# A change to a kernel

A Trainium2 kernel in raw Bass. Each change is traced through the code before it is run; then its result is given, and at the end why.

## The inputs

From the reference program:

~~~python
kernel_name = 'mk_adaln_d1_jaxref_r8_867e32'
_drawn_inputs = setup_inputs
def setup_inputs(seed: int=0):
    np.random.seed(seed)
    _w = jnp.asarray
    def _L0_attn_setup():
        import jax, jax.numpy as jnp
        import numpy as np
        import math
        D_MODEL = 128
        NUM_HEADS = 16
        D_K = D_MODEL // NUM_HEADS
        B, S = (2, 256)
        def _linear_weight(key, out_f, in_f):
            return jax.random.normal(key, (out_f, in_f), jnp.float32) * math.sqrt(2.0 / in_f)
        key = jax.random.key(seed)
        ks = jax.random.split(key, 5)
        x = jax.random.normal(ks[0], (B, S, D_MODEL), jnp.float32)
        return {'x': x, 'Wq': _linear_weight(ks[1], D_MODEL, D_MODEL), 'bq': jnp.zeros((D_MODEL,), jnp.float32), 'Wk': _linear_weight(ks[2], D_MODEL, D_MODEL), 'bk': jnp.zeros((D_MODEL,), jnp.float32), 'Wv': _linear_weight(ks[3], D_MODEL, D_MODEL), 'bv': jnp.zeros((D_MODEL,), jnp.float32), 'Wo': _linear_weight(ks[4], D_MODEL, D_MODEL), 'bo': jnp.zeros((D_MODEL,), jnp.float32)}
    _L0_attn_in = _L0_attn_setup()
    def _L0_ffn_setup():
        import jax, jax.numpy as jnp
        import numpy as np
        B, T, E = (2, 256, 128)
        NEXP, TOPK, INTER = (8, 2, 176)
        key = jax.random.key(seed)
        ks = jax.random.split(key, 5)
        s = 0.02
        return {'x': jax.random.normal(ks[0], (B, T, E), dtype=jnp.float32), 'gate_w': jax.random.normal(ks[1], (NEXP, E), dtype=jnp.float32) * s, 'wg': jax.random.normal(ks[2], (NEXP, INTER, E), dtype=jnp.float32) * s, 'wu': jax.random.normal(ks[3], (NEXP, INTER, E), dtype=jnp.float32) * s, 'wd': jax.random.normal(ks[4], (NEXP, E, INTER), dtype=jnp.float32) * s}
    _L0_ffn_in = _L0_ffn_setup()
    _L0_c = _w((lambda *s: np.random.randn(*s).astype(np.float32) * 0.05)(16, 128))
    _L0_wmod = _w((lambda *s: np.random.randn(*s).astype(np.float32) * 0.05)(128, 6 * 128) * 128 ** (-0.5))
    _d = {'L0_attn_x': _L0_attn_in['x'], 'L0_attn_Wq': _L0_attn_in['Wq'], 'L0_attn_bq': _L0_attn_in['bq'], 'L0_attn_Wk': _L0_attn_in['Wk'], 'L0_attn_bk': _L0_attn_in['bk'], 'L0_attn_Wv': _L0_attn_in['Wv'], 'L0_attn_bv': _L0_attn_in['bv'], 'L0_attn_Wo': _L0_attn_in['Wo'], 'L0_attn_bo': _L0_attn_in['bo'], 'L0_ffn_gate_w': _L0_ffn_in['gate_w'], 'L0_ffn_wg': _L0_ffn_in['wg'], 'L0_ffn_wu': _L0_ffn_in['wu'], 'L0_ffn_wd': _L0_ffn_in['wd'], 'L0_c': _L0_c, 'L0_wmod': _L0_wmod}
    _x0 = _d['L0_attn_x']
    _d['L0_attn_x'] = jax.random.normal(jax.random.fold_in(jax.random.key(seed), 1), (16, 512, 128), dtype=_x0.dtype)
    del _x0
    return _d
def setup_inputs(seed=0):
    import zlib
    import numpy as np
    out = dict(_drawn_inputs(seed))
    spreads = {'L0_attn_bq': (0.0, 0.687),
     'L0_attn_bk': (0.0, 0.8),
     'L0_attn_bv': (0.0, 0.1),
     'L0_attn_bo': (0.0, 0.327)}
    factors = {'L0_ffn_gate_w': 8.0, 'L0_ffn_wg': 8.0, 'L0_ffn_wu': 8.0, 'L0_ffn_wd': 8.0}
    for name, (base, spread) in spreads.items():
        noise = np.random.default_rng([zlib.crc32(name.encode()), seed]).standard_normal(out[name].shape)
        drawn = base * np.exp(spread * noise) if base else spread * noise
        out[name] = jnp.asarray(drawn.astype(out[name].dtype))
    for name, factor in factors.items():
        out[name] = (out[name] * factor).astype(out[name].dtype)
    return out
~~~

## The kernel

This version passes the check below. Parts that the changes do not touch are left out, as marked.

~~~python
import math
from contextlib import ExitStack
import concourse.bass as bass
import numpy as np
from concourse import mybir
F32 = mybir.dt.float32
BF16 = mybir.dt.bfloat16
I32 = mybir.dt.int32
U32 = mybir.dt.uint32
ALU = mybir.AluOpType
ACT = mybir.ActivationFunctionType
AX = mybir.AxisListType
P = 128
NB, S, D = 16, 512, 128
NH, DK = 16, 8
NE, INTER = 8, 176
QT = S // P
# ... lines 18 to 21 left out
EPS = 1e-5
SCALE = 1.0 / math.sqrt(DK)
PAIRS = NH // 2
# ... lines 25 to 27 left out
TERMS = 6
SIDE = 64
STACK = TERMS * DK
SHIFT = SIDE - 2
# ... lines 32 to 38 left out
STEPS = NH * QT // 2
# ... lines 40 to 48 left out
BLANKS = 2 * NSB * NE
# ... lines 50 to 57 left out
ROW_C, ROW_S, ROW_KEEP, ROW_AT, ROW_BASE, ROW_G = (sum((D, D, 1, 1, NE)[:i]) for i in range(6))
ROW_N = ROW_G + D
MAP_TILE, MAP_TRI, MAP_THR, MAP_FILL, MAP_N = (sum((TILES, NE * NE, FULL, NSB * NE)[:i]) for i in range(5))
MAP_STEPS = 14
ROOT_SEED = float(0x5F3759DF)
LATE = ([(NB, k) for k in range(GROUP, NH)] + [(NB + 1, 2), None, None, None, (NB + 1, 3), None]
        + [(NB + 1, k) for k in range(6, 12)] + [None, (NB + 2, 2)])
# ... lines 65 to 71 stand in the diff
    assert f(n + 4) - f(n + 2) == f(n + 2) - f(n)
    return d * (f(n + 2) - f(n)) + f(n)
def wait(eng, sem, f, n, d):
    v = lin(f, n, d)
    if not isinstance(v, int) or v > 0:
        eng.wait_ge(sem, v)
def batch_of(n, d):
    return n if d is None else d * 2 + n
def along(eng, sem, f, q, d):
    v = f(q) if d is None else d * (f(q + 1) - f(q)) + f(q)
# ... lines 82 to 99 left out
def adaln_block(nc, x, Wq, bq, Wk, bk, Wv, bv, Wo, bo, gate_w, wg, wu, wd, c, wmod,
                ident_c, tri_c, rank_c, slots_c, map_c, place_c, out):
    with ExitStack() as ctx:
        def sb(name, shape, dt=F32):
            return ctx.enter_context(nc.sbuf_tensor(name, shape, dt))
        def sem(name):
            return ctx.enter_context(nc.semaphore(name))
        q_parts_d = nc.dram_tensor("q_parts_d", [NB, TERMS, P, S], BF16, kind="Internal").ap()
        k_parts_d = nc.dram_tensor("k_parts_d", [NB, TERMS, P, S], BF16, kind="Internal").ap()
# ... lines 109 to 119 left out
        place = sb("place", [P, 2 * QT + BLANKS])
# ... lines 121 to 151 left out
        q_st = [sb(f"q_st{i}", [P, PAIRS, S], BF16) for i in range(2)]
        k_st = [sb(f"k_st{i}", [P, PAIRS, S], BF16) for i in range(2)]
# ... lines 154 to 169 left out
        o_s = [sb(f"o_s{i}", [P, QT, GROUP, DK + 1]) for i in range(2)]
        o_rs = [sb(f"o_rs{i}", [P, QT, GROUP]) for i in range(2)]
        o_n = sb("o_n", [P, QT, NH, DK])
        o_t = sb("o_t", [P, S])
        z = sb("z", [P, S])
        x_r = sb("x_r", [P, QT, D])
        prm_t = sb("prm_t", [P, PRM])
# ... lines 177 to 183 stand in the diff
        route = sb("route", [P, 5, QT, NE])
        chosen = sb("chosen", [P, 2, QT, NE])
        top = sb("top", [P, 4, QT])
        odds = sb("odds", [P, 3, QT])
        either = sb("either", [P, QT, NE], BF16)
        before = sb("before", [P, NE], BF16)
# ... lines 190 to 216 left out
        def stack(st):
            return st[:, :, :].rearrange("p j s -> p (j s)").bitcast(F32)
        x_in = [stack((q_st[0], k_st[0])[i % 2])[:, XW * (i // 2):XW * (i // 2 + 1)] for i in range(SLOTS)]
        part = parts(map_area[:, :])
        tile_row = part(NPAIR * PADDED)[0:1].bitcast(I32).rearrange("p (q m) -> p q m", m=PADDED)
        tile_expert = part(NPAIR * PADDED)[0:1].bitcast(I32).rearrange("p (q m) -> p q m", m=PADDED)
        fill_row = part(NSB * NE)[0:1].bitcast(I32)
# ... lines 224 to 232 left out
        y_last = y_last + [stack((q_st[1], k_st[1])[i // 2])[:, 2 * S * (i % 2):2 * S * (i % 2 + 1)] for i in range(SBB - len(y_last))]
# ... lines 234 to 239 left out
        x_all_loaded = [sem(f"x_all_loaded{i}") for i in range(4)]
        ffn_loaded = sem("ffn_loaded")
        c_ready = sem("c_ready")
        setup_filled = sem("setup_filled")
        setup_drained = sem("setup_drained")
        fills_done = sem("fills_done")
# ... lines 246 to 251 stand in the diff
        prm_stored = sem("prm_stored")
        xa_loaded = sem("xa_loaded")
        xn_ready = sem("xn_ready")
        misc_filled = sem("misc_filled")
        misc_drained = sem("misc_drained")
        pool_step = sem("pool_step")
        split_ready = sem("split_ready")
        parts_stored = [sem(f"{kind}_parts_stored") for kind in "qk"]
        stack_ready = sem("stack_ready")
# ... lines 261 to 265 left out
        st_ready = sem("st_ready")
        exps_done = sem("exps_done")
        pv_ready = sem("pv_ready")
        pv_taken = sem("pv_taken")
        o_rs_ready = sem("o_rs_ready")
        o_ready = sem("o_ready")
        xr_loaded = sem("xr_loaded")
        x1_stats = sem("x1_stats")
        stats_ready = sem("stats_ready")
        x1_stored = sem("x1_stored")
# ... lines 276 to 282 stand in the diff
        odds_ready = sem("odds_ready")
        scattered = sem("scattered")
        place_step = sem("place_step")
        rows_ready = sem("rows_ready")
        counts_summed = sem("counts_summed")
        counts_taken = sem("counts_taken")
        map_step = sem("map_step")
# ... lines 290 to 319 left out
        def gated(eng, y, gate):
            y, n = y.rearrange("p (t d) -> p t d", d=D), y.shape[1] // D
            return eng.tensor_tensor(y, y, gate.unsqueeze(1).to_broadcast([P, n, D]), ALU.mult)
        LAST_BY_POOL = (1, 4)
        def last_sum(eng, i):
            y = y_last[i][:, 0:S]
            eng.wait_ge(last_loaded[i], 48)
            eng.tensor_tensor(y, y, y_last[i][:, S:2 * S], ALU.add).then_inc(last_step[i], 1)
# ... lines 328 to 331 left out
            eng.tensor_tensor(y, y, x1_last[i], ALU.add).then_inc(last_step[i], 1)
        @block.sync
        def _(sp):
# ... lines 335 to 356 left out
            load_const(place[:, :], place_c, more_loaded)
# ... lines 358 to 365 left out
            for i in range(2):
                for side in range(2):
                    r0 = SIDE * side + SHIFT
                    sp.dma_start(k_st[i][r0:r0 + 2, :, :], ones_rows.unsqueeze(1).to_broadcast([2, PAIRS, S])
                                 ).then_inc(ones_stacked, 16)
            def store_prm(batches):
                sp.dma_start(prm_d.rearrange("b p k -> p b k")[:, batches], prm[:, batches, :]).then_inc(prm_stored, 16)
            def load_x_a(n, d):
# ... lines 374 to 379 stand in the diff
                b = batch_of(n, d)
                sp.dma_start(x_r[:, :, :], x[b].rearrange("(t p) d -> p t d", p=P)).then_inc(xr_loaded, 16)
                sp.dma_start(prm_t[:, :], prm_d[b]).then_inc(xr_loaded, 16)
            def stack_shift(b, g, d):
                wait(sp, shift_ready, lambda b: NG * b + g + 1, b, d)
                for part, rows in enumerate((shift_h, shift_l)):
                    sp.dma_start(q_st[b % 2][SHIFT + part:SIDE + SHIFT + part + 1:SIDE, 2 * g:2 * g + 2, :],
                                 rows[g % 2][:, :]).then_inc(shift_stacked, 16)
            def store_parts(i, n, d):
                b = batch_of(n, d)
                parts, dram = ((q_parts, q_parts_d), (k_parts, k_parts_d))[i]
                wait(sp, split_ready, lambda n: 2 * n + i + 1, n, d)
# ... lines 392 to 408 stand in the diff
                sp.dma_start(x1_d[b].rearrange("(t p) d -> p t d", p=P), x1_s[:, :, :]).then_inc(x1_stored, 16)
            def load_row(n, d):
                wait(sp, place_step, lambda n: PLACE_STEPS * (n - 1), n, d)
                b = batch_of(n, d)
                sp.dma_start(row[n % 2][:, :], row_d[bass.ds(b, 1), 0:ROW_G].to_broadcast([P, ROW_G])
                             ).then_inc(row_loaded[n % 2], 16)
            def values(table, high):
                return nc.values_load_multi_w_load_instructions(
                    table, engines=[mybir.EngineType.SP], min_val=0, max_val=high,
                    skip_runtime_bounds_check_because="a place within its expert's region, or behind its last row")[1]
            def fill(i):
                sp.wait_ge(map_step, MAP_STEPS * i + 2)
                for e in range(0, NE, 4):
                    n = NE * i + e
# ... lines 423 to 435 stand in the diff
                    load_x_r(b - 1, d)
                if 0 <= b < NB:
                    stack_shift(b, 2, d)
                if 0 <= b < NB:
                    stack_shift(b, 3, d)
                if 0 <= b - 1 < NB:
# ... lines 442 to 447 left out
                if b + 2 < NB:
                    store_parts(0, b + 2, d)
            sp.wait_ge(prm_ready, 2)
            store_prm(slice(0, EARLY))
            store_parts(0, 0, None)
# ... lines 453 to 477 left out
            def results(n, d, v):
                return ys_d[bass.ds(n * S + v * NB * S if d is None else d * (2 * S) + (n * S + v * NB * S), S), :
# ... lines 480 to 482 left out
            def load_sums(j, q, d):
                along(sp, out_stored[j], lambda q: 16 * (q - LAG), q, d)
                n = 2 * (q - LAG) + j
                b = n if d is None else d * 2 + n
# ... lines 487 to 489 left out
                sp.dma_start(gate_l[j], row_d[bass.ds(b, 1), ROW_G:ROW_N].to_broadcast([P, D])).then_inc(sums_loaded[j], 16)
            def store_out(j, q, d):
                along(sp, sum_step[j], lambda q: 6 * (q - LAG + 1), q, d)
                n = 2 * (q - LAG) + j
                b = n if d is None else d * 2 + n
                sp.dma_start(out[b].rearrange("(t p) d -> p t d", p=P), by_tile(y_sum[j][:, 0:S])).then_inc(out_stored[j], 16)
            def pair(q, d=None):
                for m in range(PAIR):
# ... lines 498 to 505 left out
                    if q >= LAG and m in LOAD_AT:
                        load_sums(LOAD_AT.index(m), q, d)
                    if q >= LAG and m >= PAIR - 2:
                        store_out(m - (PAIR - 2), q, d)
            def rows_of(q, m, d):
                place_q = slice(q, q + 1) if d is None else bass.ds(d + q, 1)
                return values(tile_row[:, place_q, m:m + 4].rearrange("p q m -> p (q m)"), X_ROWS - P)
            LOAD_AT = [SLOTS - AHEAD, SLOTS - AHEAD + 1]
            STORE_X1_AT = divmod(LATE.index((NB, 10)) + 2, PAIR)
# ... lines 515 to 534 left out
            sp.dma_start(gate_last.rearrange("p (b d) -> p b d", d=D),
                         row_d[NB - SBB:NB, ROW_G:ROW_N].unsqueeze(0).to_broadcast([P, SBB, D])).then_inc(gates_loaded, 16)
# ... lines 537 to 554 left out
        def _(pe):
# ... lines 556 to 586 left out
            def misc_step(kind, n, g, d):
# ... lines 588 to 618 left out
                elif kind == "h2T":
                    wait(pe, h2_ready, lambda n: n + 1, n, d)
# ... lines 621 to 629 left out
                elif kind == "where":
                    wait(pe, route_step, lambda n: ROUTE_STEPS * n + 12, n, d)
                    wait(pe, place_step, lambda n: PLACE_STEPS * n, n, d)
                    pe.matmul(misc[:, 0:QT * NE], trib[:, :], either[:, :, :].rearrange("p t e -> p (t e)"), start=True, stop=False)
                    for t in range(QT - 1):
                        pe.matmul(misc[:, NE * (t + 1):QT * NE], onesb[:, :],
                                  either[:, t:t + 1, :].to_broadcast([P, QT - 1 - t, NE]), start=False, stop=False)
                    mm = pe.matmul(misc[:, 0:QT * NE], onesb[:, :], before[:, :].unsqueeze(1).to_broadcast([P, QT, NE]),
# ... lines 638 to 647 left out
            def slot(b, k, d=None):
# ... lines 649 to 652 left out
                    for half in range(2):
                        t, step = 2 * (hh % 2) + half, 2 * k + half
                        if looks:
                            if k == 8 and half == 0:
                                wait(pe, stack_ready, lambda b: 16 * STACK_DMAS * (b + 2), b, d)
                            wait(pe, maxes_done, lambda b: STEPS * b + step + AHEAD_STEPS - 1, b, d)
                            for side in range(2):
                                rows = slice(SIDE * side, SIDE * side + SHIFT)
                                mm = pe.matmul(ps[:, 2 * half + side, :], q_st[bs % 2][rows, js, P * t:P * (t + 1)],
                                               k_st[bs % 2][rows, js, :], start=True, stop=True)
                            mm.then_inc(scores_ready, 1)
                        if exps:
                            if hh == 0 and half == 0:
                                wait(pe, shift_stacked, lambda b: 32 * (NG * b + g + 1), b, d)
                            wait(pe, exps_done, lambda b: STEPS * b + step, b, d)
                            for side in range(2):
                                rows = slice(SIDE * side, SIDE * side + SHIFT + 2)
                                mm = pe.matmul(ps[:, 2 * EXP_AREA + side, :], k_st[b % 2][rows, j, P * t:P * (t + 1)],
                                               q_st[b % 2][rows, j, :], start=True, stop=True)
                            mm.then_inc(st_ready, 1)
# ... lines 673 to 713 left out
            pe.wait_ge(exps_done, STEPS * NB)
# ... lines 715 to 741 left out
            def pair(q, d=None):
                experts = {}
                def read_experts(m, back=0):
                    place_q = slice(q - back, q - back + 1) if d is None else bass.ds(d + (q - back), 1)
                    experts.update(zip(range(m - back * PAIR, min(m + 4, PAIR) - back * PAIR), nc.values_load_multi_w_load_instructions(
                        tile_expert[:, place_q, m:m + 4].rearrange("p q m -> p (q m)"),
                        engines=[mybir.EngineType.PE], min_val=0, max_val=NE - 1,
                        skip_runtime_bounds_check_because="a count of at most NE experts, limited to NE - 1")[1]))
# ... lines 750 to 782 left out
        def _(act):
            act.wait_ge(consts_loaded, 16 * N_CONSTS)
            act.activation(c_silu[:, :], c_nat[:, :], ACT.Silu).then_inc(c_ready, 1)
            act.copy(b_perm[:, :].rearrange("p (h e j) -> p j h e", h=2, e=DK),
                     b_nat[0:2, :].rearrange("p (j h e) -> p j h e", h=2, e=DK)).then_inc(c_ready, 1)
            act.wait_ge(setup_filled, SETUP_W + 1)
            bank = ps[:, SETUP_W % 2, :]
            for i in range(2):
                act.copy(w_t[:, i, :].rearrange("p (h e j) -> p j h e", h=2, e=DK),
                         bank[:, P * i:P * (i + 1)].rearrange("p (j h e) -> p j h e", h=2, e=DK))
# ... lines 793 to 822 left out
            def misc_drain(kind, n, d):
# ... lines 824 to 830 left out
                elif kind == "v":
                    wait(act, pv_ready, lambda n: NG * (n - 1), n, d)
                    ins = act.copy(v_aug[n % 2][:, :, :, 0:DK], misc.rearrange("p (t h e) -> p t h e", t=QT, e=DK))
# ... lines 834 to 841 left out
            def group_drain(kind, n, g, d):
# ... lines 843 to 846 left out
                else:
                    wait(act, o_ready, lambda n: NG * n + g - 1, n, d)
                    ins = act.copy(o_s[g % 2][:, :, :, :],
                                   misc.rearrange("p (t i e) -> p t i e", t=QT, i=GROUP)[:, :, :, 0:DK + 1])
                ins.then_inc(misc_drained, 1)
            def slot(b, k, d=None):
                    g, hh = divmod(k, GROUP)
                    s = NG * b + g
                    for half in range(2):
                        t, step = 2 * (hh % 2) + half, 2 * k + half
                        if 0 <= s < NS:
                            pair_at = 2 * (hh // 2)
                            wait(act, st_ready, lambda b: STEPS * b + step + 1, b, d)
# ... lines 860 to 871 left out
                    if k == 10 and 0 <= b - 2 < NB:
                        wait(act, route_step, lambda b: ROUTE_STEPS * (b - 2) + 14, b, d)
                        wait(act, place_step, lambda b: PLACE_STEPS * (b - 2), b, d)
# ... lines 875 to 921 left out
        def _(dve):
# ... lines 923 to 927 left out
            def inverse_root(step, v, y, t):
                step(dve.tensor_scalar(y.bitcast(I32), v.bitcast(I32), -0.5, ROOT_SEED, ALU.mult, ALU.add))
                for _ in range(3):
                    step(dve.scalar_tensor_tensor(t, y, -0.5, y, ALU.mult, ALU.mult))
                    step(dve.tensor_tensor(t, t, v, ALU.mult))
                    step(dve.scalar_tensor_tensor(y, t, 1.5, y, ALU.add, ALU.mult))
            settled(dve.memset(before[:, :], 0.0))
            def moments(quarters):
# ... lines 936 to 945 left out
                settled(dve.tensor_scalar(rs4[:, 0, tiles], mv[:, tiles, 1], EPS, None, ALU.add))
                inverse_root(settled, rs4[:, 0, tiles], rs4[:, 1, tiles], rs4[:, 2, tiles])
                rstd = rs4[:, 1, tiles].rearrange("p (b t) -> p b t", t=QT)
                settled(dve.tensor_copy(prm[:, batches, RSTD:RSTD + QT], rstd))
                return dve.scalar_tensor_tensor(prm[:, batches, NMR:NMR + QT],
                                                mv[:, tiles, 0].rearrange("p (b t) -> p b t", t=QT), -1.0, rstd, ALU.mult, ALU.mult)
            def away_from_zero(gate, scratch, to):
                sign, size, neg = scratch
                settled(dve.tensor_scalar(sign, gate, 0.0, 2.0, ALU.is_ge, ALU.mult))
                settled(dve.tensor_scalar(sign, sign, -1.0, None, ALU.add))
                settled(dve.tensor_scalar(neg, gate, -1.0, None, ALU.mult))
                settled(dve.tensor_tensor(size, neg, gate, ALU.max))
                settled(dve.tensor_scalar(size, size, 0.25, None, ALU.max))
                return dve.tensor_tensor(to, sign, size, ALU.mult)
# ... lines 960 to 962 left out
            dve.tensor_scalar(prm[:, :, CA], mod[:, 1, :], 1.0, None, ALU.add).then_inc(prm_ready, 1)
            settled(away_from_zero(mod[:, 2, :], (gtmp[:, i, :] for i in range(3)), prm[:, :, GA]))
            dve.tensor_scalar(prm[:, :, GABO], prm[:, :, GA], bias[:, 3:4], None, ALU.mult).then_inc(prm_ready, 1)
# ... lines 966 to 968 left out
            settled(dve.tensor_scalar(row_s[:, ROW_C:ROW_C + D], mod_r[:, 1, :], 1.0, None, ALU.add))
            away_from_zero(mod_r[:, 2, :], (gtmp_r[:, i, :] for i in range(3)), row_s[:, ROW_G:ROW_N]).then_inc(prm_ready, 1)
            dve.wait_ge(more_loaded, 16 * N_MORE)
            def invert_sums(n, g, d):
                wait(dve, misc_drained, lambda n: at["o", NG * n + g] + 1, n, d)
                wait(dve, o_ready, lambda n: NG * n + g - 1, n, d)
                dve.reciprocal(o_rs[g % 2][:, :, :], o_s[g % 2][:, :, :, DK]).then_inc(o_rs_ready, 1)
            def take_x1(n, d):
# ... lines 977 to 979 left out
                wait(dve, h2_ready, lambda n: n, n, d)
                dve.tensor_tensor(x1_s[:, :, :].rearrange("p t d -> p (t d)"), misc,
                                  x_r[:, :, :].rearrange("p t d -> p (t d)"), ALU.add).then_inc(misc_drained, 1)
            def wide(v):
                return v.unsqueeze(2).to_broadcast([P, QT, NE])
            def router_step(i, n, d):
# ... lines 986 to 988 left out
                if 2 <= i <= 14:
                    wait(dve, route_step, lambda n: ROUTE_STEPS * n + i - 1, n, d)
                if i == 0:
                    wait(dve, misc_filled, lambda n: at["score", n] + 1, n, d)
                    wait(dve, route_step, lambda n: ROUTE_STEPS * n, n, d)
                    dve.tensor_copy(scores.rearrange("p t e -> p (t e)"), misc[:, 0:QT * NE]).then_inc(misc_drained, 1)
                elif i == 18:
                    wait(dve, misc_filled, lambda n: at["where", n] + 1, n, d)
                    wait(dve, row_loaded[n % 2], lambda n: 16 * (n // 2 + 1), n, d)
                    dve.tensor_tensor(place_all, misc[:, 0:QT * NE].rearrange("p (t e) -> p t e", e=NE),
                                      row[n % 2][:, ROW_BASE:ROW_G].unsqueeze(1).to_broadcast([P, QT, NE]), ALU.add
                                      ).then_inc(misc_drained, 1)
                else:
# ... lines 1002 to 1007 left out
                    elif i in (3, 9):
                        ins = dve.tensor_tensor(tmp, eq, rank[:, :, :], ALU.mult)
                    elif i in (4, 10):
                        ins = dve.tensor_reduce(first_rank, tmp, AX.X, ALU.max)
                    elif i in (5, 11):
                        if i == 5:
                            wait(dve, place_step, lambda n: PLACE_STEPS * n, n, d)
                        ins = dve.tensor_tensor(one_hot if i == 5 else two_hot, tmp, wide(first_rank), ALU.is_equal)
                    elif i == 6:
                        ins = dve.scalar_tensor_tensor(left, one_hot, -3.0e38, scores, ALU.mult, ALU.add)
                    elif i == 12:
                        ins = dve.tensor_tensor(either[:, :, :], one_hot, two_hot, ALU.add)
                    elif i == 13:
                        ins = dve.tensor_reduce(chosen_n[:, :], either[:, :, :].rearrange("p t e -> p e t"), AX.X, ALU.add)
                    elif i == 14:
                        ins = dve.tensor_tensor(margin, second, best, ALU.subtract)
                    elif i == 15:
                        ins = dve.tensor_copy(chosen_all[:, batch_of(n, d) if d is None else bass.ds(batch_of(n, d), 1), :],
                                              chosen_n[:, :])
                    elif i == 16:
                        wait(dve, odds_ready, lambda n: n + 1, n, d)
                        ins = dve.tensor_scalar(odds[:, 1, :], odds[:, 0, :], 1.0, None, ALU.add)
                    elif i == 17:
# ... lines 1031 to 1067 stand in the diff
                    g, hh = divmod(k, GROUP)
                    s = NG * b + g
                    looks = 0 <= s + 2 < NS
                    for t in range(QT):
                        spot = QT * k + t
                        if 0 <= b - 1 < NB:
                            if k == STATS_AT and t == 0:
                                wait(dve, misc_drained, lambda b: at["x1", b - 1] + 1, b, d)
# ... lines 1076 to 1082 stand in the diff
                            if hh == 0 and t == 0 and s >= 0:
                                wait(dve, misc_filled, lambda b: at["shift", NG * b + g] + 1, b, d)
                            wait(dve, scores_ready, lambda b: STEPS * b + step + AHEAD_STEPS + 1, b, d)
                            dve.tensor_reduce(maxes[g % 2][:, :, hh // 2, tile:tile + 1], ps[:, 2 * area:2 * area + 2, :],
                                              AX.X, ALU.max).then_inc(maxes_done, 1)
                        other = (misc_at(b, k, 0) if t == 2 else misc_at(b, k - 1, 1) if t == 0 and k else None)
                        if other and other[0] == "x1":
# ... lines 1090 to 1092 left out
                        if 0 <= b - 1 < NB:
                            if k == STATS_AT:
                                dve.bn_stats(st_b[:, t, :], x1_s[:, t, :]).then_inc(x1_stats, 1)
                            if spot == AGGR_AT:
                                for i in range(QT):
                                    ins = dve.bn_aggr(mv_b[:, i, :], st_b[:, i, :])
                                ins.then_inc(stats_ready, 1)
# ... lines 1100 to 1103 left out
            def make_map(s, i):
                if i == 0:
                    dve.wait_ge(route_step, ROUTE_STEPS * SBB * (s + 1))
                    ins = dve.tensor_reduce(counts, chosen_all[:, SBB * s:SBB * (s + 1), :].rearrange("p b e -> p e b"), AX.X, ALU.add)
                else:
                    dve.wait_ge(map_step, MAP_STEPS * s + i)
                if i == 1:
# ... lines 1111 to 1118 left out
                    ins = dve.tensor_tensor(fill_row[:, NE * s:NE * (s + 1)], count,
                                            maps[:, MAP_FILL + NE * s:MAP_FILL + NE * (s + 1)], ALU.add)
                elif i == 2:
                    ins = dve.tensor_tensor(needs, count.unsqueeze(2).to_broadcast([1, NE, FULL]),
                                            maps[:, MAP_THR:MAP_FILL].unsqueeze(1).to_broadcast([1, NE, FULL]), ALU.is_gt)
                elif i == 3:
                    ins = dve.tensor_reduce(need, needs, AX.X, ALU.add)
                elif i == 4:
                    ins = dve.tensor_tensor(uptos, need.unsqueeze(1).to_broadcast([1, NE, NE]),
                                            maps[:, MAP_TRI:MAP_THR].rearrange("p (e f) -> p e f", f=NE), ALU.mult)
                elif i == 5:
                    ins = dve.tensor_reduce(upto, uptos, AX.X, ALU.add)
                elif i == 6:
                    ins = dve.tensor_tensor(done, upto.unsqueeze(1).to_broadcast([1, TILES, NE]),
                                            maps[:, MAP_TILE:MAP_TRI].unsqueeze(2).to_broadcast([1, TILES, NE]), ALU.is_le)
                elif i == 7:
                    ins = dve.tensor_reduce(owner, done, AX.X, ALU.add)
                elif i == 8:
                    ins = dve.tensor_tensor(done, done, need.unsqueeze(1).to_broadcast([1, TILES, NE]), ALU.mult)
                elif i == 9:
                    ins = dve.tensor_reduce(start, done, AX.X, ALU.add)
                elif i == 10:
                    ins = dve.tensor_tensor(start, maps[:, MAP_TILE:MAP_TRI], start, ALU.subtract)
                elif i == 11:
                    ins = dve.scalar_tensor_tensor(start, owner, float(REGION), start, ALU.mult, ALU.add)
                elif i in (12, 13):
                    table, v, ops = ((tile_row, start, (float(s * REGIONS * REGION), float(P), ALU.add, ALU.mult)),
# ... lines 1146 to 1164 left out
            def sum_part(j, i, q, d):
# ... lines 1166 to 1172 left out
                if op == 0:
                    ins = dve.tensor_tensor(y, y, y_sum[j][:, S + half * S // 2:S + (half + 1) * S // 2], ALU.add)
                elif op == 1:
                    ins = gated(dve, y, gate_l[j])
                else:
                    ins = dve.tensor_tensor(y, y, x1_l[j][:, own], ALU.add)
                ins.then_inc(sum_step[j], 1)
            SUM_AT = [PAIR - 8, PAIR - 7]
            def pair(q, d=None):
                for m in range(PAIR):
# ... lines 1183 to 1187 left out
                    if i < NTILE:
                        along(dve, silu_done, lambda q: PAIR * q + m + 1, q, d)
                        along(dve, hidt_ready, lambda q: PAIR * q + m - 1, q, d)
                        dve.tensor_tensor(hid[m % 2], silu[m % 2], ps[:, GU_BANK + m % 2, INTER:2 * INTER], ALU.mult
# ... lines 1192 to 1212 left out
            pair(NPAIR)
            for i in range(SBB):
                if i not in LAST_BY_POOL:
                    last_sum(dve, i)
        @block.gpsimd
        def _(pool):
# ... lines 1219 to 1224 stand in the diff
                pool.memset(v_aug[i][:, :, :, DK:DK + 1], 1.0).then_inc(fills_done, 1)
            for st in q_st + k_st:
                pool.memset(stack(st), 0.0).then_inc(stacks_cleared, 1)
            pool.wait_ge(consts_loaded, 16 * N_CONSTS)
            pool.memset(ones[:, :], 1.0).then_inc(fills_done, 1)
            pool.memset(onesb[:, :], 1.0).then_inc(fills_done, 1)
            pool.wait_ge(more_loaded, 16 * N_MORE)
            pool.tensor_copy(trib[:, :], tri[:, :]).then_inc(fills_done, 1)
            pool.tensor_copy(blank[:, XW - 1:].bitcast(U32), place[:, 2 * QT:]).then_inc(one_ready, 1)
            pool.tensor_copy(place_u[:, :], place[:, 0:2 * QT]).then_inc(one_ready, 1)
            def split(kind, n, d):
# ... lines 1236 to 1238 left out
                wait(pool, parts_stored[i], lambda n: 48 * n, n, d)
                pool.tensor_tensor(parts[:, high, :], full[:, :], one[:, :].to_broadcast([P, S]), ALU.mult).then_inc(pool_step, 1)
                wait(pool, pool_step, lambda n: 6 * n + 3 * i + 1, n, d)
                pool.tensor_tensor(parts[:, mid, :], full[:, :], parts[:, high, :], ALU.subtract).then_inc(pool_step, 1)
                wait(pool, split_ready, lambda n: 2 * n + i, n, d)
                pool.tensor_tensor(rest[:, :], full[:, :], parts[:, high, :], ALU.subtract).then_inc(pool_step, 1)
# ... lines 1245 to 1262 stand in the diff
                wait(pool, misc_drained, lambda n: at["shift", NG * n + g] + 1, n, d)
                wait(pool, shift_stacked, lambda n: 32 * (NG * n + g - 1), n, d)
                pool.tensor_tensor(shift_h[g % 2][:, :], shift_n[g % 2][:, :], one[0:4 * QT, :].to_broadcast([4 * QT, P]),
                                   ALU.mult).then_inc(shift_high, 1)
                wait(pool, shift_high, lambda n: NG * n + g + 1, n, d)
                pool.tensor_tensor(shift_l[g % 2][:, :], shift_n[g % 2][:, :], shift_h[g % 2][:, :], ALU.subtract
                                   ).then_inc(shift_ready, 1)
            def divide_o(n, g, d):
                wait(pool, o_rs_ready, lambda n: NG * n + g + 1, n, d)
                pool.tensor_tensor(o_n[:, :, GROUP * g:GROUP * (g + 1), :], o_s[g % 2][:, :, :, 0:DK],
                                   o_rs[g % 2][:, :, :].unsqueeze(3).to_broadcast([P, QT, GROUP, DK]), ALU.mult
                                   ).then_inc(o_ready, 1)
            def place_rows(n, d):
                weight, result_at = h2[n % 2][:, :, :, D], h2[n % 2][:, :, :, D + 1].bitcast(U32)
                done = lambda i: wait(pool, place_step, lambda n: PLACE_STEPS * n + i, n, d)
                wait(pool, misc_drained, lambda n: at["where", n] + 1, n, d)
                pool.tensor_tensor(spread[:, :, :].rearrange("p (v t) e -> p v t e", t=QT), chosen[:, :, :, :],
                                   route[:, 4:5, :, :].to_broadcast([P, 2, QT, NE]), ALU.mult).then_inc(place_step, 1)
                done(1)
                pool.tensor_tensor(halves[:, :, :], spread[:, :, 0:NE // 2], spread[:, :, NE // 2:NE], ALU.add).then_inc(place_step, 1)
                done(2)
                pool.tensor_tensor(quarters[:, :, :], halves[:, :, 0:NE // 4], halves[:, :, NE // 4:NE // 2], ALU.add
# ... lines 1285 to 1287 left out
                pool.tensor_tensor(rows_f[:, :], quarters[:, :, 0], quarters[:, :, 1], ALU.add).then_inc(place_step, 1)
                pool.tensor_tensor(with_n[:, :], before[:, :], chosen_n[:, :], ALU.add).then_inc(place_step, 1)
                done(5)
                pool.tensor_tensor(before[:, :], with_n[:, :], row[n % 2][:, ROW_KEEP:ROW_KEEP + 1].to_broadcast([P, NE]), ALU.mult
                                   ).then_inc(place_step, 1)
                pool.tensor_tensor(weight[:, 0, :], odds[:, 2, :], one[:, :].to_broadcast([P, QT]), ALU.mult).then_inc(place_step, 1)
                pool.tensor_tensor(weight[:, 1, :], odds[:, 0, :], odds[:, 2, :], ALU.mult).then_inc(place_step, 1)
                done(4)
                pool.tensor_tensor(result_at, place_u[:, :].rearrange("p (v t) -> p v t", t=QT),
                                   row[n % 2][:, ROW_AT:ROW_AT + 1].bitcast(U32).unsqueeze(2).to_broadcast([P, 2, QT]), ALU.add
# ... lines 1298 to 1300 left out
                wait(pool, place_step, lambda n: PLACE_STEPS * (n + 1), n, d)
                pool.tensor_tensor(rows_met[:, :], one[:, :], one[:, :], ALU.mult).then_inc(rows_ready, 1)
# ... lines 1303 to 1346 left out
            def pair(q, d=None):
                for m in range(PAIR):
                    i = PAIR * q + m
                    if i == LATE.index((NB, 5)):
                        o_of(NB, -1, None)
                    if i == LATE.index((NB, 15)) + 1:
                        second_norm(NB - 1, None)
                    for n, first, burst in ((NB - 2, LATE.index((NB + 1, 2)) + 1, 1), (NB - 1, len(LATE), 2)):
# ... lines 1355 to 1358 left out
                    if d is None:
                        pool.wait_ge(y_taken, i + 1)
                    else:
                        along(pool, gone_step, lambda q: PAIR * (q - LATE_PAIRS) + m + 1, q, d)
                        along(pool, y_taken, lambda q: PAIR * q + m + 1, q, d)
                        pool.tensor_tensor(gone[:, :], one[:, :], one[:, :], ALU.mult).then_inc(gone_step, 1)
# ... lines 1365 to 1368 left out
            pool.tensor_tensor(gone[:, :], one[:, :], one[:, :], ALU.mult).then_inc(gone_step, 1)
# ... lines 1370 to 1376 left out
def shape_constants():
# ... lines 1378 to 1386 left out
    place = np.arange(P)[:, None] + np.concatenate([np.arange(QT) * P, NB * S + np.arange(QT) * P,
                                                    2 * NB * S + np.arange(BLANKS) * P])[None, :]
    return {"ident_c": np.eye(P, dtype=f32), "tri_c": np.triu(np.ones((P, P), f32), 1),
            "rank_c": np.ascontiguousarray(rank), "slots_c": slots, "map_c": maps.astype(f32)[None, :], "place_c": place.astype(f32)}
# ... lines 1391 to 1402 left out
~~~

## The check

Each version is built for the chip and then run in the instruction-level simulator with its race detector on. The run must end, and the outputs must be finite and agree with the reference within bounds. A version can fail by a data race, a semaphore race, a deadlock, NaN or inf, wrong values, a read of memory that it has not written, or a refusal by the build. The simulator fills memory that was never written with NaN and refuses most reads of bytes that still belong to an earlier tile.

## Change 1, to the kernel above

~~~diff
--- before.py
+++ after.py
@@ -65,7 +65,7 @@
 LATE_PAIRS = 2
 COUNT_AT = (NB - 1, 0)
 MAP_BURST = 3
-LN_STEPS, ROUTE_STEPS, PLACE_STEPS = 12, 17, 10
+NORM_STEPS, ROUTE_STEPS, PLACE_STEPS = 5, 17, 10
 def lin(f, n, d):
     if d is None:
         return f(n)
@@ -177,7 +177,9 @@
         x1_s = sb("x1_s", [P, QT, D])
         st_b = sb("st_b", [P, QT, 6])
         mv_b = sb("mv_b", [P, QT, 2])
-        ln2 = sb("ln2", [P, 4, QT])
+        ln2 = sb("ln2", [P, 2, QT])
+        eps = sb("eps", [P, 1])
+        minus_half = sb("minus_half", [P, 1])
         row = [sb(f"row{i}", [P, ROW_G]) for i in range(2)]
         h2 = [sb(f"h2_{i}", [P, 2, QT, XW]) for i in range(2)]
         h2_t = sb("h2_t", [P, S])
@@ -246,6 +248,7 @@
         stacks_cleared = sem("stacks_cleared")
         ones_ready = sem("ones_ready")
         one_ready = sem("one_ready")
+        norm_consts = sem("norm_consts")
         ones_stacked = sem("ones_stacked")
         dve_step = sem("dve_step")
         prm_ready = sem("prm_ready")
@@ -276,7 +279,6 @@
         row_stored = sem("row_stored")
         row_loaded = [sem(f"row_loaded{i}") for i in range(2)]
         blank_stored = sem("blank_stored")
-        ln_step = sem("ln_step")
         ln2_step = sem("ln2_step")
         h2_ready = sem("h2_ready")
         route_step = sem("route_step")
@@ -374,6 +376,8 @@
                 wait(sp, misc_drained, lambda n: at["hT", n - 1] + 1 if n > 1 else 0, n, d)
                 b = batch_of(n, d)
                 sp.dma_start(x_a[:, :, :], x[b].rearrange("(t p) d -> p t d", p=P)).then_inc(xa_loaded, 16)
+                if n > 1:
+                    wait(sp, st_ready, lambda n: STEPS * (n - 2), n, d)
                 sp.dma_start(prm_a[:, :], prm_d[b]).then_inc(xa_loaded, 16)
             def load_x_r(n, d):
                 wait(sp, misc_drained, lambda n: at["x1", n - 1] + 1 if n else 0, n, d)
@@ -392,17 +396,20 @@
                 for first, n_parts, u in PART_RUNS[i]:
                     sp.dma_start(dram[b][u:u + n_parts].rearrange("u r s -> r u s"), parts[:, first:first + n_parts, :]
                                  ).then_inc(parts_stored[i], 16)
-            def load_stacks(n, d):
+            def load_stack(i, n, d):
                 b = batch_of(n, d)
-                if d is None and n <= 1:
-                    sp.wait_ge(ones_stacked, 64)
-                for i, st, dram in ((0, q_st, q_parts_d), (1, k_st, k_parts_d)):
-                    wait(sp, parts_stored[i], lambda n: 48 * (n + 1), n, d)
-                    for side in range(2):
-                        lo = SIDE * side
-                        sp.dma_start(st[n % 2][lo:lo + STACK, :, :].rearrange("p j s -> p (j s)"),
-                                     dram[b][:, lo:lo + SIDE, :].rearrange("u (e j) s -> u e (j s)", e=DK)
-                                     ).then_inc(stack_ready, 16)
+                st, dram = ((q_st, q_parts_d), (k_st, k_parts_d))[i]
+                if i == 0:
+                    if d is None and n <= 1:
+                        sp.wait_ge(ones_stacked, 64)
+                    if d is None and n == NB - 1:
+                        sp.wait_ge(st_ready, STEPS * (NB - 2))
+                wait(sp, parts_stored[i], lambda n: 48 * (n + 1), n, d)
+                for side in range(2):
+                    lo = SIDE * side
+                    sp.dma_start(st[n % 2][lo:lo + STACK, :, :].rearrange("p j s -> p (j s)"),
+                                 dram[b][:, lo:lo + SIDE, :].rearrange("u (e j) s -> u e (j s)", e=DK)
+                                 ).then_inc(stack_ready, 16)
             def store_x1(n, d):
                 wait(sp, misc_drained, lambda n: at["x1", n] + 1, n, d)
                 b = batch_of(n, d)
@@ -423,13 +430,16 @@
                     for j, r0 in enumerate(values(fill_row[:, n:n + 4], X_ROWS - P)):
                         sp.dma_start(xs_d[bass.ds(r0, P), :], blank[:, n + j:n + j + XW]).then_inc(filled, 16)
             def batch(b, d=None):
+                if b + 1 < NB:
+                    store_parts(1, b + 1, d)
                 if b + 2 < NB and b >= 0:
                     load_x_a(b + 2, d)
+                if b + 1 < NB:
+                    load_stack(0, b + 1, d)
                 if 0 <= b < NB:
                     stack_shift(b, 1, d)
                 if b + 1 < NB:
-                    store_parts(1, b + 1, d)
-                    load_stacks(b + 1, d)
+                    load_stack(1, b + 1, d)
                 if b == -1:
                     load_x_a(1, d)
                 if 0 <= b - 1 < NB:
@@ -1031,37 +1041,15 @@
                         wait(dve, route_step, lambda n: ROUTE_STEPS * n + 16, n, d)
                         ins = dve.reciprocal(odds[:, 2, :], odds[:, 1, :])
                     ins.then_inc(route_step, 1)
-            def norm_step(i, n, d):
-                v, y, nmr, t = (ln2[:, j, :] for j in range(4))
-                if i == 0:
-                    wait(dve, stats_ready, lambda n: n + 1, n, d)
-                    wait(dve, h2_ready, lambda n: n, n, d)
-                    ins = dve.tensor_scalar(v, mv_b[:, :, 1], EPS, None, ALU.add)
-                else:
-                    wait(dve, ln_step, lambda n: LN_STEPS * n + i, n, d)
-                    if i == 1:
-                        ins = dve.tensor_scalar(y.bitcast(I32), v.bitcast(I32), -0.5, ROOT_SEED, ALU.mult, ALU.add)
-                    elif i == LN_STEPS - 1:
-                        ins = dve.scalar_tensor_tensor(nmr, mv_b[:, :, 0], -1.0, y, ALU.mult, ALU.mult)
-                    elif i % 3 == 2:
-                        ins = dve.scalar_tensor_tensor(t, y, -0.5, y, ALU.mult, ALU.mult)
-                    elif i % 3 == 0:
-                        ins = dve.tensor_tensor(t, t, v, ALU.mult)
-                    else:
-                        ins = dve.scalar_tensor_tensor(y, t, 1.5, y, ALU.add, ALU.mult)
-                ins.then_inc(ln_step, 1)
             BATCH_TILES = NH * QT
             STATS_AT = 11
             AGGR_AT = QT * (STATS_AT + 1)
-            NORM_AT = [AGGR_AT + 2 + i for i in range(LN_STEPS)]
             ROUTER_AT = ([BATCH_TILES + 27 + i for i in range(16)] + [BATCH_TILES + 46, BATCH_TILES + 47]
                          + [2 * BATCH_TILES + 11])
             def later_steps(b, spot, d):
                 for lag in (1, 2, 3):
                     n, place = b - lag, BATCH_TILES * (lag - 1) + spot
                     if 0 <= n < NB:
-                        if place in NORM_AT:
-                            norm_step(NORM_AT.index(place), n, d)
                         if place in ROUTER_AT:
                             router_step(ROUTER_AT.index(place), n, d)
             def slot(b, k, d=None):
@@ -1076,7 +1064,7 @@
                                 wait(dve, stats_ready, lambda b: b - 1, b, d)
                             if spot == AGGR_AT:
                                 wait(dve, x1_stats, lambda b: 4 * b, b, d)
-                                wait(dve, ln_step, lambda b: LN_STEPS * (b - 1), b, d)
+                                wait(dve, h2_ready, lambda b: b - 1, b, d)
                         if looks and t % 2 == 0:
                             step, tile = 2 * k + t // 2, 2 * (hh % 2) + t // 2
                             area = step % 2
@@ -1219,6 +1207,9 @@
             pool.memset(ones_rows, 1.0).then_inc(ones_ready, 1)
             pool.memset(one[:, :], 1.0).then_inc(one_ready, 1)
             pool.memset(blank[:, :], 0.0).then_inc(one_ready, 1)
+            pool.memset(eps[:, :], EPS).then_inc(norm_consts, 1)
+            pool.memset(minus_half[:, :], -0.5).then_inc(norm_consts, 1)
+            pool.wait_ge(norm_consts, 2)
             pool.wait_ge(one_ready, 2)
             for i in range(2):
                 pool.memset(v_aug[i][:, :, :, DK + 1:VW], 0.0).then_inc(fills_done, 1)
@@ -1245,18 +1236,21 @@
                 wait(pool, pool_step, lambda n: 6 * n + 3 * i + 3, n, d)
                 pool.tensor_tensor(parts[:, low, :], rest[:, :], parts[:, mid, :], ALU.subtract).then_inc(split_ready, 1)
             def second_norm(n, d):
-                rstd, nmr = (ln2[:, v, :].unsqueeze(2).to_broadcast([P, QT, D]) for v in (1, 2))
+                mean, var, rstd = mv_b[:, :, 0], ln2[:, 0, :], ln2[:, 1, :]
                 scale, shift_by = (row[n % 2][:, c0:c0 + D].unsqueeze(1).to_broadcast([P, QT, D]) for c0 in (ROW_C, ROW_S))
                 to, again = (h2[n % 2][:, v, :, 0:D] for v in range(2))
                 wait(pool, row_loaded[n % 2], lambda n: 16 * (n // 2 + 1), n, d)
                 wait(pool, scattered, lambda n: 16 * 2 * QT * (n - 1), n, d)
-                wait(pool, ln_step, lambda n: LN_STEPS * (n + 1), n, d)
-                pool.tensor_tensor(to, x1_s[:, :, :], rstd, ALU.mult).then_inc(ln2_step, 1)
-                wait(pool, ln2_step, lambda n: 3 * n + 1, n, d)
-                pool.tensor_tensor(to, to, nmr, ALU.add).then_inc(ln2_step, 1)
-                wait(pool, ln2_step, lambda n: 3 * n + 2, n, d)
+                wait(pool, stats_ready, lambda n: n + 1, n, d)
+                pool.tensor_tensor(var, mv_b[:, :, 1], eps[:, :].to_broadcast([P, QT]), ALU.add).then_inc(ln2_step, 1)
+                pool.tensor_tensor(to, x1_s[:, :, :], mean.unsqueeze(2).to_broadcast([P, QT, D]), ALU.subtract).then_inc(ln2_step, 1)
+                wait(pool, ln2_step, lambda n: NORM_STEPS * n + 1, n, d)
+                pool.tensor_tensor(rstd, var, minus_half[:, :].to_broadcast([P, QT]), ALU.pow).then_inc(ln2_step, 1)
+                wait(pool, ln2_step, lambda n: NORM_STEPS * n + 3, n, d)
+                pool.tensor_tensor(to, to, rstd.unsqueeze(2).to_broadcast([P, QT, D]), ALU.mult).then_inc(ln2_step, 1)
+                wait(pool, ln2_step, lambda n: NORM_STEPS * n + 4, n, d)
                 pool.tensor_tensor(to, to, scale, ALU.mult).then_inc(ln2_step, 1)
-                wait(pool, ln2_step, lambda n: 3 * n + 3, n, d)
+                wait(pool, ln2_step, lambda n: NORM_STEPS * n + 5, n, d)
                 pool.tensor_tensor(again, to, shift_by, ALU.add)
                 pool.tensor_tensor(to, to, shift_by, ALU.add).then_inc(h2_ready, 1)
             def split_shift(n, g, d):
~~~

### Trace

1. Hunks in order.
- Constants: `LN_STEPS` 12 becomes `NORM_STEPS` 5.
- SBUF: `ln2` shrinks from 4 to 2 planes; new `eps` and `minus_half`, each [P, 1].
- Semaphores: `norm_consts` is added, `ln_step` removed.
- `load_x_a`: a wait on `st_ready` stands before the `prm_a` load when n > 1.
- `load_stacks` is split into `load_stack(0)` for q and `load_stack(1)` for k, with a special wait at n == NB-1.
- `batch`: k part stores come first, then `load_x_a`, the q stack, shift 1 and the k stack.
- DVE: `norm_step` and its places go; the aggregation wait changes to `h2_ready`.
- Pool: two memsets and a wait; `second_norm` computes var, rstd and x-mean itself.

2. Does any printed line still use a removed name? `LN_STEPS` and `ln_step` stood in `norm_step`, `NORM_AT`, the AGGR wait and `second_norm`; all are edited. `ROOT_SEED` still serves `inverse_root`. No remaining use is printed; the left-out ranges cannot be checked.

3. `ln2_step` count, n = 0: var 1, subtract 2, pow 3, mult by rstd 4, mult by scale 5. The waits are 1 before pow, 3 before mult by rstd, 4 before scale and 5 before the final adds. For n = 1 the base is 5, so they are 6, 8, 9, 10; for n = 15 they are 76, 78, 79, 80. Five increments match `NORM_STEPS`.
The only partial wait is `NORM_STEPS * n + 1`, with var and the subtract both in flight. Could the subtract supply that 1 before var ends? The GPSIMD page of the Trainium skill says every core receives the same instructions and starts N+1 only after its own share of N, while completion needs all eight cores. So the subtract's completion implies var's, and pow reads a finished var.

4. Reuse of `ln2`: var of batch n+1 overwrites what pow of n read. Batch n waited for 3 (pow done) before mult by rstd, so the write comes later. The next rstd overwrites what the mult read; the count of 4 was waited for. Both close inside the previous `second_norm`.

5. First reads of the new constants: `pool.wait_ge(norm_consts, 2)` follows two memsets with one increment each, and every reader is later on Pool. `eps[:, :].to_broadcast([P, QT])` has the form of `one[:, :].to_broadcast([P, S])`. All operands are fp32 in SBUF, so the no-PSUM rule holds. `ALU.pow` in a Pool `tensor_tensor`: the Trainium skill does not say whether it is accepted. In value, (var + 1e-5)^-0.5 is the wanted inverse root, and (x-mean)*rstd equals x*rstd - mean*rstd.

6. `mv_b` and `x1_s` across engines. Pool waits `stats_ready` >= n+1, carried by the last `bn_aggr`, which follows `x1_stats` and so the `take_x1` write. For reuse, at iteration b the aggregation for batch b-1 waits `h2_ready` >= b-1, meaning batches 0..b-2 finished `second_norm`: b = 1 waits for nothing, b = 8 for 7, b = 16 for 15. The last `h2` add follows waits covering both reads of `mv_b`. `take_x1(n)` still waits `h2_ready` >= n before overwriting `x1_s`.
Is the aggregation wait a new cycle? `take_x1(b-1)`, earlier on DVE in dataflow, already waits for that same value. Nothing new is demanded.

7. q and k stacks: who still reads slot n%2 when `load_stack(0, n)` starts? Batch n-2 does. In `batch(b)`, n = b+1, and `load_x_a(b+2)` ahead on the same queue waits `STEPS * b` = `STEPS*(n-1)`. `st_ready` reaches that when batches 0..n-2 have done every exp matmul. For n = 2 it is one whole batch (32); for n = 8 it is 224. For n = 15, b = 14, `b + 2 < NB` is false, and the explicit `STEPS * (NB - 2)` = 448 covers batches 0..13. That batch must be outside the dynamic loop, since `b + 2 < NB` is a static test, so `d is None` holds. Score matmuls of batch n-2 precede its last exp matmuls on the PE, which completes in program order.
The k load comes later on the same queue, after that wait. First trips: n = 0 and n = 1 have no earlier reader and wait `ones_stacked` 64 in the q half, issued ahead of the k half.

8. Rows: the loads write 0..47 and 64..111; shifts and ones use 62-63 and 126-127. Moving the q load ahead of `stack_shift(b, 1)` cannot overlap it, and the two are in different slots anyway.

9. `stack_ready` totals: could increments of batch 1 meet the wait for batch 0 (64)? The q load of batch 1 now precedes `stack_shift(0, 1)`, which formerly implied that scores had begun, and `st_ready` waits for 0 there. `batch` prints shifts 1, 2 and 3 only; shift 0 of each batch would have to lie in the left-out lines before `store_parts(0, b + 2)`, for batch b+1, hence in `batch(-1)`. Its `shift_ready` >= 1 requires batch 0 scores, which are behind the PE wait for 64. For later n, the `st_ready` wait puts the load behind the PE wait at k == 8. That closes, apart from the unseen line.

10. DRAM order: q waits `parts_stored[0]` 48*(n+1), whose next stores come at the end of the same `batch`; k waits its own 48*(n+1). Each total is complete before its read.

11. Could the new SP order deadlock? `store_parts(1, b+1)` waits `split_ready` 2*(b+1)+2 before `stack_shift(b, 1)`, which the PE needs at k = 4 of batch b. That is a cycle only if the kT projection or Pool split of b+1 lies after slot 4 of batch b. The misc schedule is left out. The PE wait for the b+1 stacks at k == 8 and the q store of b+1 at the end of the previous `batch` put k's split near the start of batch b. The `st_ready` wait for batch b-1 needs shift 3 of b-1, issued in the previous `batch`. `load_x_a(b+2)` serves hT of b+2, whose load waits for hT of b+1. No cycle follows from the printed lines.

12. Weighing: the riskiest new access is the early q stack load, closed by `wait(sp, st_ready, lambda n: STEPS * (n - 2), n, d)` and its NB-1 twin. The norm's counts and reuse close. Remaining risks, in order, are a queue cycle through the unseen misc schedule and a refusal of `ALU.pow`. The forecast is a pass.

Verdict before the run: it passes the check (chance of passing: 76 in 100).

### Result

The version passed the check. It also gave the right result on a Trainium2 chip.

## Why change 1 passed

A near version deadlocked:

~~~text
DeadlockException: Deadlock detected!
simulate(): machine quiescent with 48 timeline(s) still parked — deadlock:
  core 0 I-11228: parked on SemWait { wait: SyncWait { sync_type: semaphore, id: 127, ant_name: Some("scores_ready"), wait_mode: sem_ge_imm, wait_value: Some(1), wait_reg: None }, receive_overhead_ns: 7 }
  core 0 I-13708: parked on SemWait { wait: SyncWait { sync_type: semaphore, id: 121, ant_name: Some("misc_drained"), wait_mode: sem_ge_imm, wait_value: Some(7), wait_reg: None }, receive_overhead_ns: 35 }
[cut]
~~~

From that version to this one (the hunks that bear on the fault; 9 others are left out):

~~~diff
--- before.py
+++ after.py
@@ -433,4 +435,5 @@
                 if b + 2 < NB and b >= 0:
                     load_x_a(b + 2, d)
+                if b + 1 < NB:
                     load_stack(0, b + 1, d)
                 if 0 <= b < NB:
~~~

The easiest place to break is the guard over the q load in `batch`. `load_x_a(b + 2, d)` needs `if b + 2 < NB and b >= 0:`, but `load_stack(0, b + 1, d)` must run wherever a batch b + 1 exists. Its own line `if b + 1 < NB:` does that.

The near version lacks that line, so the q load sits under the x load's guard. At b = -1 that guard is false and batch 0's q stack is never loaded. Only the k half arrives: two transfers, 32 increments of `stack_ready` where four transfers make 64. At b = -1 the first score matmuls stand behind the PE's `k == 8` wait for `16 * STACK_DMAS * (b + 2)`, which is 64 at four transfers a batch (the line of `STACK_DMAS` is left out), so `scores_ready` never reaches 1. Batch 1's q load would add the missing 32, but it is likely queued behind shift 0 of batch 0 (in left-out lines, as step 9 inferred), which needs those scores. The message shows an instruction parked on exactly that value; the `misc_drained` wait of 7 is likely downstream. At b = 14 the guard is false again and batch 15's q stack would be skipped too (not run).

The rule comes from the code: work moved next to other work must keep its own index range.

Slot reuse also holds: `STEPS * (n - 2)` in `load_x_a` precedes the load, and at n = 15 `sp.wait_ge(st_ready, STEPS * (NB - 2))`, 448, replaces it. The norm hunks remove `ln_step` along with all its printed waits and do not explain the hang.

The trace in hindsight. Step 7 came nearest to the deciding place: it saw that `b + 2 < NB` fails at b = 14, and it covered n = 0 and n = 1. It never set the two guards side by side at b = -1, though, and the final weighing named slot reuse as the risk. Recounted: STEPS is 32, so 32, 224 and 448 stand; the `ln2_step` waits for n = 15 are 76, 78, 79 and 80; the rows are 0..47 and 64..111.

Step 9 rested on the unseen place of shift 0, step 11 on the misc schedule, and step 7 on where the dynamic loop ends. The result settles the queue-cycle doubt, and that `ALU.pow` on Pool builds and gives right values in the simulator and on the chip.

To carry over. When one loader is split and a part moved beside another load with a different index offset, evaluate both guards at the first and last trips, here b = -1 and b = NB - 2. Count that every batch still gets all the increments its reader waits for.
